# A change to a kernel

A Trainium2 kernel in Tile for eight cores. Each change is traced through the code before it is run; then its result is given, and at the end why.

## The inputs

From the reference program:

~~~python
kernel_name = 'mk_seq_postln_d1_jaxref_r4_3dbb13'
~~~

The reference program's inputs, by name, type and shape, before any split over the cores:

~~~text
L0_attn_u: bfloat16 [2, 2048, 256]
L0_attn_in_proj_w: bfloat16 [256, 1288]
L0_attn_conv_weight: bfloat16 [768, 1, 4]
L0_attn_conv_bias: bfloat16 [768]
L0_attn_dt_bias: bfloat16 [8]
L0_attn_A_log: bfloat16 [8]
L0_attn_D_param: bfloat16 [8]
L0_attn_norm_weight: bfloat16 [512]
L0_attn_out_proj_w: bfloat16 [512, 256]
L0_ffn_Wr: bfloat16 [256, 8]
L0_ffn_W1: bfloat16 [8, 256, 1024]
L0_ffn_b1: bfloat16 [8, 1024]
L0_ffn_W2: bfloat16 [8, 1024, 256]
L0_ffn_b2: bfloat16 [8, 256]
~~~

## The kernel

This version passes the check below. Parts that the changes do not touch are left out, as marked.

~~~python
import concourse.bass as bass
from concourse import mybir
from concourse.libnrt import PhysicalAddress, get_dma_mask_from_physical, logical_to_physical_core_id
from concourse.kernels.custom_comms.operand import DstId, remote_transfer
BF = mybir.dt.bfloat16
F32 = mybir.dt.float32
I16 = mybir.dt.int16
ACT = mybir.ActivationFunctionType
ALU = mybir.AluOpType
AX = mybir.AxisListType
NT = 4
H = 8
E = 8
CAP = 64
LIMIT = 64
NP = 4
EPS = 1e-5
def input_shard_spec():
    return {"L0_attn_u": ("core_a", ("core_b", "hbm"), None)}
def route(arm, dst_rank):
    base = arm.logical - arm.logical % 8
    pd = logical_to_physical_core_id(base + dst_rank, arm.node_id_4, trn_type="TRN2")
    pa = PhysicalAddress.from_phys(pd)
    return DstId(rid=pa.rid, pnc=pa.pnc), get_dma_mask_from_physical(arm.pa.phys, pd)
def pick(mask, taken, n):
    eng = [e for e in range(16) if (mask & ~taken) >> e & 1][:n]
    assert len(eng) == n
    return sum(1 << e for e in eng)
def kernel(tc, ins, outs):
# ... lines 30 to 34 left out
    V, S, G, T = nc.vector, nc.scalar, nc.gpsimd, nc.tensor
    def after(later, earlier, sync=False):
        cls = mybir.DependencyClass.Sync if sync else mybir.DependencyClass.NoSync
        tc.add_manual_dep(later.ins, earlier.ins.name, mybir.DependencyInfo(cls, mybir.DependencyReason.DATA), reason="order")
    from contextlib import ExitStack
    with ExitStack() as top:
        sb = top.enter_context(tc.sbuf_pool(name="sb", bufs=1))
        ps = top.enter_context(tc.psum_pool(name="ps", bufs=4))
        def pa(shape, dt, name):
            return ps.tile(shape, dt, name=name, tag="a", bufs=2)
        def ph_(shape, dt, name):
            return ps.tile(shape, dt, name=name, tag="h", bufs=2)
        def py_(shape, dt, name):
            return ps.tile(shape, dt, name=name, tag="y", bufs=2)
        def pc_(i, shape, dt, name):
            return ps.tile(shape, dt, name=name, tag=f"c{i}", bufs=1)
        turn = [0]
        def pn(shape, dt, name):
            i = turn[0] % 6
            turn[0] += 1
            return (ph_, py_, lambda *x: pc_(0, *x), ph_, py_, lambda *x: pc_(1, *x))[i](shape, dt, name)
        inbox = sb.tile([128, 3, 512], BF, name="inbox")
        tin = sb.tile([128, 2, 4], F32, name="tin")
        halo = sb.tile([3, 256], BF, name="halo")
        every = sb.tile([128, 8, 1024], BF, name="every")
        cc = top.enter_context(tc.collective(replica_groups=[list(range(8))],
                                             shared_outs=[inbox[:], tin[:], halo[:], every[:]], sems=6))
        ut = sb.tile([128, NT, 256], BF, name="ut")
        nc.sync.dma_start(out=ut[:], in_=u.rearrange("b (t p) d -> p (b t) d", p=128))
        w_in = sb.tile([128, 2, 1288], BF, name="w_in", tag="w_in")
        winr = win.rearrange("(k p) c -> p k c", p=128)
        nc.scalar.dma_start(out=w_in[:, :, 512:1288], in_=winr[:, :, 512:1288])
        dtb = sb.tile([128, H], BF, name="dtb")
        nc.sync.dma_start(out=dtb[:], in_=ins["L0_attn_dt_bias"][:].partition_broadcast(128))
        alog = sb.tile([128, H], BF, name="alog")
        nc.sync.dma_start(out=alog[:], in_=ins["L0_attn_A_log"][:].partition_broadcast(128))
        cw = sb.tile([128, 6, 4], BF, name="cw")
        nc.sync.dma_start(out=cw[:], in_=ins["L0_attn_conv_weight"].rearrange("(c p) o k -> p c (o k)", p=128))
        cb_bf = sb.tile([128, 6], BF, name="cb_bf")
        nc.sync.dma_start(out=cb_bf[:], in_=ins["L0_attn_conv_bias"].rearrange("(c p) -> p c", p=128),)
        wr = sb.tile([128, 2, E + 1], BF, name="wr")
# ... lines 76 to 78 left out
        dcol = sb.tile([128, 4], BF, name="dcol")
# ... lines 80 to 82 left out
        w_out = sb.tile([128, 4, 256], BF, name="w_out")
        nc.sync.dma_start(out=w_out[:], in_=wout.rearrange("(c p) d -> p c d", p=128))
        nw = sb.tile([128, 4], BF, name="nw")
        nc.sync.dma_start(out=nw[:], in_=ins["L0_attn_norm_weight"].rearrange("(c p) -> p c", p=128))
        b1r = sb.tile([64, 128], BF, name="b1r")
        nc.sync.dma_start(out=b1r[:], in_=ins["L0_ffn_b1"].rearrange("e (ft f) -> (e ft) f", f=128))
        b2 = sb.tile([E, 256], BF, name="b2")
        nc.sync.dma_start(out=b2[:], in_=ins["L0_ffn_b2"][:, :])
        w1 = sb.tile([128, E, 2, 1024], BF, name="w1")
        w2 = sb.tile([128, E, 8, 256], BF, name="w2")
        def load_w(i, behind=None):
            e = i // 2
            if i % 2 == 0:
                d = nc.sync.dma_start(out=w1[:, e], in_=W1d[e].rearrange("(k p) f -> p k f", p=128))
            else:
                d = nc.sync.dma_start(out=w2[:, e], in_=W2d[e].rearrange("(ft p) d -> p ft d", p=128))
            if behind is not None:
                after(d, behind, sync=True)
        for i in range(4):
            load_w(i)
        ones = sb.tile([128, 512], BF, name="ones")
        V.memset(ones[:], 1.0)
        zer = sb.tile([128, 512], BF, name="zer")
        V.memset(zer[:], 0.0)
        ident = sb.tile([128, 128], BF, name="ident")
        G.affine_select(out=ident[:], in_=ones[:, 0:128], pattern=[[-1, 128]], compare_op=ALU.is_equal, fill=0.0, base=0, channel_multiplier=1)
        le = sb.tile([128, 128], BF, name="le")
        G.affine_select(out=le[:], in_=ones[:, 0:128], pattern=[[1, 128]], compare_op=ALU.is_ge, fill=0.0, base=0, channel_multiplier=-1)
        gt = sb.tile([128, 128], BF, name="gt")
        G.affine_select(out=gt[:], in_=ones[:, 0:128], pattern=[[-1, 128]], compare_op=ALU.is_gt, fill=0.0, base=0, channel_multiplier=1)
        S.preload_act_table_set("natural_log_exp_and_others")
        pw = pa([128, 512], F32, "pw")
        for i in range(9):
            T.matmul(pw[:], lhsT=ones[:, 0:128], rhs=ones[:], start=True, stop=True)
        for arm in tc.SwitchCoreId([mybir.EngineType.Pool], n=512):
            r = arm.logical % 8
            q = r % 4
            dst, mask = route(arm, r - q + (q + 1) % 4)
            cc.remote_dma_fused([remote_transfer(dst_ids=[dst], dma_engine_mask=pick(mask, 0, 1), remote_sem=cc.sems[0].sem,
                                                 src=ut[125:128, NT - 1, :] if q < 3 else zer[0:3, 0:256], dst=halo[:])])
        cc.wait_inc(cc.sems[0], 1, acquire=[halo[:]])
        dgs = sb.tile([128, 3072], BF, name="dgs", tag="dgs")[:].rearrange("p (c i j) -> p c i j", c=6, i=4)
# ... lines 125 to 127 left out
        uT = sb.tile([128, 2, 515], BF, name="uT")
        for k in range(2):
            p = pa([128, 512], BF, "puT")
            for t in range(NT):
                T.transpose(p[:, t * 128:(t + 1) * 128], ut[:, t, k * 128:(k + 1) * 128], ident[:])
            if k == 0:
                V.tensor_copy(uT[:, k, 3:515], p[:])
            else:
                S.copy(uT[:, k, 3:515], p[:])
        xpre = sb.tile([128, 6, 515], BF, name="xpre", tag="xpre")
        xs = sb.tile([128, 6, 512], BF, name="xs")
        order = [4, 5, 0, 1, 2, 3]
        pdt = pa([128, NT, H], F32, "pdt")
        for t in range(NT):
            for k in range(2):
                T.matmul(pdt[:, t, :], lhsT=uT[:, k, 3 + t * 128:3 + (t + 1) * 128], rhs=w_in[:, k, 1280:1288], start=(k == 0), stop=(k == 1))
        sm = lambda nm: sb.tile([128, NT, H], F32, name=nm)
# ... lines 145 to 147 left out
        aexp = sb.tile([128, H], F32, name="aexp")
        S.activation(out=aexp[:], in_=alog[:], func=ACT.Exp)
        S.activation(out=eu[:], in_=nab[:], func=ACT.Exp)
        V.tensor_scalar(out=wv[:], in0=eu[:], scalar1=1.0, scalar2=None, op0=ALU.add)
        S.activation(out=lnw[:], in_=wv[:], func=ACT.Ln)
# ... lines 153 to 160 left out
        dAb = sb.tile([128, 2, NT, H], BF, name="dAb")
# ... lines 162 to 164 left out
        for i, ct in enumerate(order):
# ... lines 166 to 168 left out
            if i % 3 == 2:
                V.tensor_copy(xpre[:, ct, 3:515], p[:])
            else:
                S.copy(xpre[:, ct, 3:515], p[:])
        won = sb.tile([128, 4, 272], BF, name="won")
        woT = sb.tile([128, 2, 512], BF, name="woT", tag="woT")
        for k in range(2):
            p = pn([128, 512], BF, "pwo")
            for ct in range(4):
                T.transpose(p[:, ct * 128:(ct + 1) * 128], w_out[:, ct, k * 128:(k + 1) * 128], ident[:])
            S.copy(woT[:, k, :], p[:])
        ph = pa([128, 2, 4], BF, "ph")
        for k in range(2):
            T.transpose(ph[:, k, 0:3], halo[:, k * 128:(k + 1) * 128], ident[0:3, 0:3])
        V.tensor_copy(uT[:, :, 0:3], ph[:, :, 0:3])
        p3 = pa([128, 6, 4], F32, "p3")
        for ct2 in range(6):
            for k in range(2):
                p3_i = T.matmul(p3[:, ct2, 0:3], lhsT=w_in[:, k, 512 + ct2 * 128:512 + (ct2 + 1) * 128], rhs=uT[:, k, 0:3], start=(k == 0), stop=(k == 1))
        V.tensor_copy(xpre[:, :, 0:3], p3[:, :, 0:3])
        prv = pa([128, 3, NT, H], F32, "prv")
        for j, lhs in enumerate((ones[:, 0:128], gt[:], le[:])):
            for hl in range(2):
                a = T.matmul(prv[:, j].rearrange("p t h -> p (t h)"), lhsT=lhs, rhs=dAb[:, hl].rearrange("p t h -> p (t h)"), start=(hl == 0), stop=(hl == 1))
                after(a, p3_i)
        tt = sb.tile([128, 9, 4], F32, name="tt")
# ... lines 195 to 198 left out
        tmsg = sb.tile([128, 4], F32, name="tmsg")
# ... lines 200 to 202 left out
        nwf = sb.tile([128, 4], F32, name="nwf")
        late = V.tensor_copy(nwf[:], nw[:])
        after(late, dA_i)
        ww = sb.tile([128, 4, E], F32, name="ww")
        uwr = sb.tile([128, NT, E], F32, name="uwr")
        swr = sb.tile([128, E], F32, name="swr")
        def router_weights(behind):
            a = G.tensor_scalar(out=swr[:], in0=ww9[:, 4, 0:E], scalar1=-1.0 / 256, scalar2=None, op0=ALU.mult)
            after(a, behind)
            sw4 = swr[:].unsqueeze(1).to_broadcast([128, 4, E])
            G.tensor_tensor(out=ww[:], in0=ww9[:, 0:4, E:E + 1].to_broadcast([128, 4, E]), in1=sw4, op=ALU.mult)
            G.tensor_tensor(out=ww[:], in0=ww[:], in1=ww9[:, 0:4, 0:E], op=ALU.add)
            G.tensor_tensor(out=ww[:], in0=ww[:], in1=nwf[:].unsqueeze(2).to_broadcast([128, 4, E]), op=ALU.mult)
            G.tensor_copy(won[:, :, 256:264], ww[:])
            G.tensor_tensor(out=won[:, :, 264:272], in0=ww[:], in1=won[:, :, 256:264], op=ALU.subtract)
            G.tensor_tensor(out=uwr[:], in0=u9[:, :, E:E + 1].to_broadcast([128, NT, E]), in1=sw4, op=ALU.mult)
            G.tensor_tensor(out=uwr[:], in0=uwr[:], in1=u9[:, :, 0:E], op=ALU.add)
        mhalf = sb.tile([128, 4], F32, name="mhalf")
        V.memset(mhalf[:], -0.5)
        rank = sb.tile([128, E], F32, name="rank")
        G.iota(rank[:], pattern=[[-1, E]], base=E, channel_multiplier=0, allow_small_or_imprecise_dtypes=True)
        lt = sb.tile([128, 128], BF, name="lt")
        G.affine_select(out=lt[:], in_=ones[:, 0:128], pattern=[[1, 128]], compare_op=ALU.is_gt, fill=0.0, base=0, channel_multiplier=-1)
        iot = sb.tile([128, 512], I16, name="iot")
        G.iota(iot[:], pattern=[[1, 512]], base=0, channel_multiplier=0)
        sbase = sb.tile([128, E], BF, name="sbase")
        G.iota(sbase[:], pattern=[[1, E]], base=0, channel_multiplier=0, allow_small_or_imprecise_dtypes=True)
        late = V.tensor_scalar(out=sbase[:], in0=sbase[:], scalar1=CAP / 128.0, scalar2=None, op0=ALU.mult)
        after(late, dA_i)
        for arm in tc.SwitchCoreId([mybir.EngineType.Pool], n=512):
            r = arm.logical % 8
            q = r % 4
            trs, taken = [], 0
            for k in range(2):
# ... lines 237 to 239 left out
                trs.append(remote_transfer(dst_ids=[dst], dma_engine_mask=m, remote_sem=cc.sems[4].sem,
                                           src=tmsg[:] if q + k + 1 < 4 else zer[:, 0:8].bitcast(F32), dst=tin[:, k, :]))
            cc.remote_dma_fused(trs)
        cc.wait_inc(cc.sems[4], 2, acquire=[tin[:]])
        rev, ecs, wst = (sm(n) for n in ("rev", "ecs", "wst"))
        tde = sb.tile([128, 9, 4], F32, name="tde")
        S.activation(out=rev[:], in_=prv[:, 1], func=ACT.Exp)
# ... lines 247 to 250 left out
        cb = sb.tile([128, 6], F32, name="cb")
        late = V.tensor_copy(cb[:], cb_bf[:])
        after(late, wst_i)
        cwf = sb.tile([128, 4], F32, name="cwf")
        late = V.tensor_copy(cwf[:], cw[:, 3, :])
        after(late, dA_i)
        acc = sb.tile([128, 512], F32, name="acc", tag="M2")
# ... lines 258 to 262 left out
        for c in range(NT):
            Al = sb.tile([128, H, 128], BF, name="Al", tag=f"Al{c}")
# ... lines 265 to 269 left out
        econ = sb.tile([128, 16], F32, name="econ")
        V.memset(econ[:], 2.718281828459045)
        tix = sb.tile([128, 2, 4], F32, name="tix")
# ... lines 273 to 276 left out
        tie = sb.tile([128, 2, 4], F32, name="tie")
        G.tensor_tensor(out=tie[:].rearrange("p k c -> p (k c)"), in0=econ[:, 0:8], in1=tix[:].rearrange("p k c -> p (k c)"), op=ALU.pow)
        din = sb.tile([128, 8, 128], BF, name="din")
        G.affine_select(out=din[:], in_=tie[:].rearrange("p k c -> p (k c)").unsqueeze(2).to_broadcast([128, 8, 128]), pattern=[[0, 8], [-1, 128]],
                        compare_op=ALU.is_equal, fill=0.0, base=0, channel_multiplier=1)
        ddk = sb.tile([128, 6, 4, 128], BF, name="ddk", tag="ddk")
        xt = sb.tile([128, NT, 512], BF, name="xt", tag="xt")
        xdt = sb.tile([128, NT, 512], BF, name="xdt")
        xw = sb.tile([128, NT, 512], BF, name="xw", tag="xw")
        Bt = sb.tile([128, NT, 128], BF, name="Bt")
        SlT = sb.tile([128, 3, 4, 128], BF, name="SlT", tag="SlT")
        Sbf = sb.tile([128, NT, 512], BF, name="Sbf", tag="Sbf")
        msg = sb.tile([128, 4, 128], BF, name="msg")
        gz = sb.tile([128, NT, 512], BF, name="gz")
        with tc.manual_schedule(engines={mybir.EngineType.PE, mybir.EngineType.Activation, mybir.EngineType.DVE}):
            def silu(ct, src, cols=slice(0, 512)):
                a = S.activation(out=xs[:, ct, cols], in_=src, func=ACT.Silu, bias=cb[:, ct:ct + 1])
                after(a, last_exp)
            def conv(ct, cols=(0, 512)):
                p = pn([128, 512], F32, "pcv")
                lo, hi = cols
                for i in range(4):
                    T.matmul(p[:, 0:hi - lo], lhsT=dgs[:, ct, i, :], rhs=xpre[:, ct, lo + i:hi + i], start=(i == 0), stop=(i == 3))
                silu(ct, p[:, 0:hi - lo], slice(lo, hi))
            def diagonals(groups):
                for j in groups:
                    for ct in range(4):
                        V.tensor_scalar(out=ddk[:, j, ct, :], in0=ident[:], scalar1=tde[:, j + 1, ct:ct + 1], scalar2=None, op0=ALU.mult)
# ... lines 305 to 311 left out
            conv(2, (256, 512))
            pb = pa([128, NT, 128], BF, "pb")
            for c in range(NT):
                T.transpose(pb[:, c, :], xs[:, 4, c * 128:(c + 1) * 128], ident[:])
            V.tensor_copy(Bt[:], pb[:])
            pg = pa([128, NT, 128], F32, "pg")
            for c in range(NT):
                T.matmul(pg[:, c, :], lhsT=xs[:, 4, c * 128:(c + 1) * 128], rhs=xs[:, 5, c * 128:(c + 1) * 128], start=True, stop=True)
            Gm = sb.tile([128, NT, 128], BF, name="Gm")
# ... lines 321 to 323 left out
            def tokx(c):
                p = pxs[c] = pn([128, H, 64], BF, "pxT")
                for ct in range(4):
                    T.transpose(p[:, 2 * ct:2 * ct + 2, :].rearrange("p h q -> p (h q)"), xs[:, ct, c * 128:(c + 1) * 128], ident[:])
                last_xw[0] = V.tensor_tensor(out=xw[:, c].rearrange("p (h q) -> p h q", h=H), in0=p[:], in1=wst[:, c].unsqueeze(2).to_broadcast([128, H, 64]), op=ALU.mult)
            def plain(c, copy=S.copy):
                copy(xt[:, c], pxs[c][:].rearrange("p h q -> p (h q)"))
            def local(c):
                p = pn([128, 4, 128], F32, "pslT")
                for ct in range(4):
                    T.matmul(p[:, ct, :], lhsT=xw[:, c, ct * 128:(ct + 1) * 128], rhs=Bt[:, c, :], start=True, stop=True)
                S.copy(SlT[:, c], p[:])
            def zmul(c):
                p = pn([128, 512], F32, "pz")
                for k in range(2):
                    T.matmul(p[:], lhsT=uT[:, k, 3 + c * 128:3 + (c + 1) * 128], rhs=w_in[:, k, 0:512], start=(k == 0), stop=(k == 1))
                return p
# ... lines 341 to 343 left out
            local(0)
            pe = pa([128, 4, 128], F32, "pend")
            pel = {0: 5, 1: 4, 2: 2}
            fin = lambda c: [T.matmul(pe[:, ct, :], lhsT=ddk[:, pel[c], ct, :], rhs=SlT[:, c, ct, :], start=(c == 0 and ct == 0), stop=False, skip_group_check=True) for ct in range(4)]
            local(1)
            plain(1)
# ... lines 350 to 354 left out
            for ct in range(4):
                T.matmul(pe[:, ct, :], lhsT=ddk[:, pel[2], ct, :], rhs=SlT[:, 2, ct, :], start=False, stop=True, skip_group_check=True)
            S.copy(msg[:], pe[:])
            zs_ = [zmul(c) for c in range(2)]
            for c in range(NT):
                last_silu = S.activation(out=gz[:, c, :], in_=zs_[c][:], func=ACT.Silu)
                if c == 1:
                    pww = pa([128, 5, E + 1], F32, "pww")
                    for ct in range(4):
                        for k in range(2):
# ... lines 365 to 367 left out
                    ww9 = sb.tile([128, 5, E + 1], F32, name="ww9")
                    S.copy(ww9[:], pww[:])
                    pu = pa([128, NT, E + 1], F32, "pu")
                    for t in range(NT):
                        for k in range(2):
                            T.matmul(pu[:, t, :], lhsT=uT[:, k, 3 + t * 128:3 + (t + 1) * 128], rhs=wr[:, k, :], start=(k == 0), stop=(k == 1))
                    u9 = sb.tile([128, NT, E + 1], F32, name="u9")
                    S.copy(u9[:], pu[:])
                    b1T = sb.tile([128, 64], F32, name="b1T")
                    pb1 = pa([128, 64], BF, "pb1")
                    T.transpose(pb1[:], b1r[:], ident[0:64, 0:64])
                    S.copy(b1T[:], pb1[:])
                    zs_ += [zmul(2), zmul(3)]
            plain(2, V.tensor_copy)
            plain(3, V.tensor_copy)
            pSs = {}
            def home(c, behind=None):
                p = pSs[c] = pc_(c % 2, [128, 4, 128], F32, "pS")
                for ct in range(4 if c else 0):
                    T.matmul(p[:, ct, :], lhsT=Bt[:, c - 1, :], rhs=xw[:, c - 1, ct * 128:(ct + 1) * 128], start=(ct == 0), stop=False, skip_group_check=True)
                    for c2 in range(c - 1):
                        j = {(0, 2): 0, (1, 3): 1, (0, 3): 3}[(c2, c)]
                        T.matmul(p[:, ct, :], lhsT=SlT[:, c2, ct, :], rhs=ddk[:, j, ct, :], start=False, stop=False, skip_group_check=True)
            home(0)
            home(1)
        dn01 = sb.tile([128, 3072], BF, name="dn01", tag="dgs")[:].rearrange("p (q n) -> p q n", q=24)
        dn = [dn01[:, 0:12], dn01[:, 12:16], dn01[:, 16:20]]
        ecx = sb.tile([128, 3, 4], F32, name="ecx")
        merged = sb.tile([128, 512], BF, name="merged")
        part = sb.tile([128, 2, 512], BF, name="part")
        G.tensor_copy(ecx[:, 0], tde[:, 0])
        last_ecx = G.tensor_tensor(out=ecx[:, 1:3], in0=tie[:], in1=tde[:, 0].unsqueeze(1).to_broadcast([128, 2, 4]), op=ALU.mult)
        def far(i, j):
            for ct in range(4):
                V.tensor_scalar(out=dn[i][:, ct], in0=ident[:], scalar1=tde[:, j, ct:ct + 1], scalar2=None, op0=ALU.mult)
        with tc.manual_schedule(engines={mybir.EngineType.DVE}):
            for q in range(12):
                V.tensor_scalar(out=dn[0][:, q], in0=ident[:], scalar1=ecx[:, q // 4, q % 4:q % 4 + 1], scalar2=None, op0=ALU.mult)
# ... lines 406 to 411 left out
        ddg = sb.tile([128, 4, 128], BF, name="ddg")
        G.affine_select(out=ddg[:], in_=dcol[:].unsqueeze(2).to_broadcast([128, 4, 128]), pattern=[[0, 4], [-1, 128]],
                        compare_op=ALU.is_equal, fill=0.0, base=0, channel_multiplier=1)
        y0 = sb.tile([128, NT, 512], BF, name="y0", tag="y0")
# ... lines 416 to 419 left out
        def decay(c):
            L = Ls[c] = sb.tile([128, H, 128], BF, name="L", tag=f"L{c}")
            for g in range(2):
                p = ph_([128, 4, 128], F32, "pseg")
                for h4 in range(4):
                    T.matmul(p[:, h4, :], lhsT=Als[c][:, g * 4 + h4, :], rhs=le[:], start=True, stop=True)
                a = S.activation(out=L[:, g * 4:(g + 1) * 4, :], in_=p[:], func=ACT.Exp)
                after(a, last_silu)
                last_L[0] = a
        def masked(c, eng):
            M = Ms[c] = sb.tile([128, H, 128], BF, name="M", tag=f"M{c}")
            eng.tensor_tensor(out=M[:], in0=Ls[c][:], in1=Gm[:, c].unsqueeze(1).to_broadcast([128, H, 128]), op=ALU.mult)
        def xdts(c):
            return G.tensor_tensor(out=h8(xdt[:, c]), in0=h8(xt[:, c]), in1=hb(dt[:, c]), op=ALU.mult)
        def within(c, behind=None):
            cs = slice(c * 128, (c + 1) * 128)
            y = Ys[c] = py_([128, 512], F32, "Y")
            for ct in range(4):
                T.matmul(y[:, ct * 128:(ct + 1) * 128], lhsT=xs[:, ct, cs], rhs=ddg[:, ct, :], start=(ct == 0), stop=False, skip_group_check=True)
            for h in range(H):
                a = T.matmul(y[:, h * 64:(h + 1) * 64], lhsT=Ms[c][:, h, :], rhs=xdt[:, c, h * 64:(h + 1) * 64], start=False, stop=False, skip_group_check=True)
                if h == 0 and behind is not None:
                    after(a, behind)
        def merge():
            q4 = lambda ap: ap.rearrange("p (c n) -> p c n", c=4)
            for k in range(2):
                G.tensor_tensor(out=q4(part[:, k]), in0=q4(inbox[:, k + 1]), in1=tie[:, k].unsqueeze(2).to_broadcast([128, 4, 128]), op=ALU.mult)
            G.tensor_tensor(out=merged[:], in0=part[:, 0], in1=part[:, 1], op=ALU.add)
            G.tensor_tensor(out=merged[:], in0=merged[:], in1=inbox[:, 0], op=ALU.add)
        def arrive(c):
            p = pSs[c]
            for ct in range(4):
                cs = slice(ct * 128, (ct + 1) * 128)
                if c >= 2:
                    T.matmul(p[:, ct, :], lhsT=merged[:, cs], rhs=dn[c - 1][:, ct], start=False, stop=True, skip_group_check=True)
                for k in range(0 if c >= 2 else 3):
                    d = dn[0][:, 4 * k + ct, :] if c else (din[:, (k - 1) * 4 + ct, :] if k else ident[:])
                    T.matmul(p[:, ct, :], lhsT=inbox[:, k, cs], rhs=d, start=(c == 0 and ct == 0 and k == 0), stop=(k == 2), skip_group_check=True)
        def keep(c, copy):
            copy(Sbf[:, c], pSs[c][:].rearrange("p c n -> p (c n)"))
        def before(c):
            yos[c] = (pa if c < 2 else ph_)([128, 512], F32, "yo")
            T.matmul(yos[c][:], lhsT=xs[:, 5, c * 128:(c + 1) * 128], rhs=Sbf[:, c], start=True, stop=True)
        def scaled_before(c):
            V.tensor_tensor(out=h8(y0[:, c]), in0=h8(yos[c][:]), in1=hb(ecs[:, c]), op=ALU.mult)
        def close(c):
            T.matmul(Ys[c][:], lhsT=ident[:], rhs=y0[:, c], start=False, stop=True, skip_group_check=True)
        def gated(c):
            V.tensor_tensor(out=yg[:, c, 0:512], in0=Ys[c][:], in1=gz[:, c], op=ALU.mult)
        xdts(0)
        xdts(1)
        for arm in tc.SwitchCoreId([mybir.EngineType.Pool], n=512):
            r = arm.logical % 8
            q = r % 4
            trs, taken = [], 0
            for k in range(3):
# ... lines 476 to 478 left out
                trs.append(remote_transfer(dst_ids=[dst], dma_engine_mask=m, remote_sem=cc.sems[1].sem,
                                           src=msg[:].rearrange("p c n -> p (c n)") if q + k + 1 < 4 else zer[:], dst=inbox[:, k, :]))
            cc.remote_dma_fused(trs)
        cc.wait_inc(cc.sems[1], 15, acquire=[inbox[:]])
        xdts(2)
        last_xdt = xdts(3)
        mark = sb.tile([128, 8], BF, name="mark")
# ... lines 486 to 489 left out
        yg = sb.tile([128, 6, 515], BF, name="yg", tag="xpre")
        def idle(n):
            p = pa([128, 512], F32, "pw")
            for i in range(n):
                T.matmul(p[:], lhsT=ones[:, 0:128], rhs=ones[:], start=True, stop=True)
        with tc.manual_schedule(engines={mybir.EngineType.PE, mybir.EngineType.Activation, mybir.EngineType.DVE}):
            decay(0)
            arrive(0)
            keep(0, V.tensor_copy)
            decay(1)
            arrive(1)
            keep(1, S.copy)
            before(0)
            masked(0, V)
# ... lines 504 to 515 left out
        ygT = sb.tile([128, 2, 1288], BF, name="ygT", tag="w_in")[:].rearrange("p a b -> p (a b)")[:, 0:2048].rearrange("p (t c n) -> p t c n", t=NT, c=4)
        x1 = sb.tile([128, NT, 256], F32, name="x1", tag="xt")
        x1h = sb.tile([128, NT, 256], BF, name="x1h", tag="woT")
        f1 = lambda nm, *d: sb.tile([128, *d], F32, name=nm)
        ss, rinv, nmr, nm2, mx, zs, pmax, sx, slot = (f1(n, NT) for n in ("ss", "rinv", "nmr", "nm2", "mx", "zs", "pmax", "sx", "slot"))
        mv = f1("mv", NT, 2)
        lg, df, ex, sc, tmp = (f1(n, NT, E) for n in ("lg", "df", "ex", "sc", "tmp"))
        oh = sb.tile([128, NT, E], BF, name="oh")
        sqj, sqv = (sb.tile([128, 512], BF, name=n) for n in ("sqj", "sqv"))
        P = [sb.tile([128, 2, 512], BF, name="P", tag=f"Al{i}") for i in range(2)]
        PT = [sb.tile([128, NP, 256], BF, name="PT", tag=f"M{i}") for i in range(2)]
        xe = sb.tile([128, 3072], BF, name="xe", tag="dgs")[:, 0:2048].rearrange("p (k e a s) -> p k e a s", k=2, e=E, a=2)
        last_po = [None]
        def busy(n, behind):
            p = ph_([128, 512], F32, "pw")
            for i in range(n):
                a = T.matmul(p[:], lhsT=ones[:, 0:128], rhs=ones[:], start=True, stop=True)
                after(a, behind, sync=(i == 0))
                after(a, last_po[0])
        def chain(hf):
# ... lines 536 to 539 left out
            for c in (2 * hf, 2 * hf + 1):
                pt = (pa if hf else ph_)([128, 4, 128], BF, "ptT")
                for ct in range(4):
                    T.transpose(pt[:, ct, :], yg[:, c, ct * 128:(ct + 1) * 128], ident[:])
                a = S.copy(ygT[:, c], pt[:])
                if c % 2 == 0:
                    S.activation(out=sqj[:], in_=yg[:, c, 0:512], func=ACT.Square, accum_out=ss[:, c:c + 1])
                else:
                    V.scalar_tensor_tensor(out=sqv[:], in0=yg[:, c, 0:512], scalar=1.0, in1=yg[:, c, 0:512], op0=ALU.mult, op1=ALU.mult, accum_out=ss[:, c:c + 1])
            V.tensor_scalar(out=rinv[:, hs], in0=ss[:, hs], scalar1=1.0 / 512, scalar2=EPS, op0=ALU.mult, op1=ALU.add)
# ... lines 550 to 554 left out
            for c in (2 * hf, 2 * hf + 1):
                po = pa([128, 272], F32, "po")
                pos.append(po)
                for ct in range(4):
                    T.matmul(po[:, 0:264], lhsT=ygT[:, c, ct], rhs=won[:, ct, 0:264], start=(ct == 0), stop=False, skip_group_check=True)
                    last_po[0] = T.matmul(po[:, 256:264], lhsT=ygT[:, c, ct], rhs=won[:, ct, 264:272], start=False, stop=(ct == 3), skip_group_check=True)
            if hf == 0:
                decay(3)
                b = S.preload_act_table_set("gelu_and_others")
                if b is not None:
                    after(b, last_L[0])
            def projected(c):
                po = pos[c % 2]
                r = sb.tile([128, 256], F32, name="r", tag=f"r{c}")
                rs.append(r)
                V.scalar_tensor_tensor(out=lg[:, c, :], in0=po[:, 256:264], scalar=rinv[:, c:c + 1], in1=uwr[:, c, :], op0=ALU.mult, op1=ALU.add)
                return V.scalar_tensor_tensor(out=r[:], in0=po[:, 0:256], scalar=rinv[:, c:c + 1], in1=ut[:, c, :], op0=ALU.mult, op1=ALU.add)
            def stats(c):
                st = sb.tile([128, 6], F32, name="st", tag=f"st{c}")
                V.bn_stats(out=st[:], in_=rs[c % 2][:])
                return st
            c0, c1 = 2 * hf, 2 * hf + 1
            projected(c0)
            st0 = stats(c0)
            projected(c1)
            V.tensor_reduce(out=mx[:, hs], in_=lg[:, hs], axis=AX.X, op=ALU.max)
            V.bn_aggr(out=mv[:, c0, :], in_=st0[:])
            for c in (c0, c1):
                V.scalar_tensor_tensor(out=sc[:, c], in0=lg[:, c], scalar=mx[:, c:c + 1], in1=rank[:], op0=ALU.is_equal, op1=ALU.mult)
            st1 = stats(c1)
            V.tensor_reduce(out=sx[:, hs], in_=sc[:, hs], axis=AX.X, op=ALU.max)
            V.bn_aggr(out=mv[:, c1, :], in_=st1[:])
            a = V.tensor_tensor(out=oh[:, hs], in0=sc[:, hs], in1=B3(sx[:, hs]), op=ALU.is_equal)
            V.tensor_scalar(out=mv[:, hs, 1], in0=mv[:, hs, 1], scalar1=EPS, scalar2=None, op0=ALU.add)
            V.tensor_scalar(out=nmr[:, hs], in0=mv[:, hs, 0], scalar1=-1.0, scalar2=None, op0=ALU.mult)
            G.tensor_tensor(out=mv[:, hs, 1], in0=mv[:, hs, 1], in1=mhalf[:, 0:2], op=ALU.pow)
            G.tensor_tensor(out=nmr[:, hs], in0=nmr[:, hs], in1=mv[:, hs, 1], op=ALU.mult)
            if hf == 0:
                home(2)
                arrive(2)
                keep(2, S.copy)
                within(2)
            yield
            ppos = pa([128, 2, E], F32, "ppos")
            T.matmul(ppos[:, 0, :], lhsT=ones[:, 0:128], rhs=sbase[:], start=True, stop=False, skip_group_check=True)
            T.matmul(ppos[:, 1, :], lhsT=ones[:, 0:128], rhs=sbase[:], start=False, stop=False, skip_group_check=True)
            T.matmul(ppos[:, 0, :], lhsT=lt[:], rhs=oh[:, 2 * hf, :], start=False, stop=False, skip_group_check=True)
            T.matmul(ppos[:, 1, :], lhsT=ones[:, 0:128], rhs=oh[:, 2 * hf, :], start=False, stop=False, skip_group_check=True)
            b = T.matmul(ppos[:, 1, :], lhsT=lt[:], rhs=oh[:, 2 * hf + 1, :], start=False, stop=True, skip_group_check=True)
            if hf == 0:
                home(3)
                arrive(3)
                before(2)
            V.tensor_tensor(out=tmp[:, hs], in0=ppos[:], in1=oh[:, hs], op=ALU.mult)
            V.tensor_reduce(out=slot[:, hs], in_=tmp[:, hs], axis=AX.X, op=ALU.add)
            for j in range(2):
                t = 2 * hf + j
                V.tensor_scalar(out=P[hf][:, j, :], in0=iot[:], scalar1=slot[:, t:t + 1], scalar2=None, op0=ALU.is_equal)
            S.activation(out=x1h[:, c0, :], in_=rs[0][:], func=ACT.Identity, scale=mv[:, c0, 1:2], bias=nmr[:, c0:c0 + 1])
            V.tensor_scalar(out=x1h[:, c1, :], in0=rs[1][:], scalar1=mv[:, c1, 1:2], scalar2=nmr[:, c1:c1 + 1], op0=ALU.mult, op1=ALU.add)
            if hf == 0:
                masked(3, V)
            for j in range(2):
                c = 2 * hf + j
                G.tensor_scalar(out=x1[:, c, :], in0=rs[j][:], scalar1=mv[:, c, 1:2], scalar2=nmr[:, c:c + 1], op0=ALU.mult, op1=ALU.add)
            yield
        def prob(hf):
            hs = slice(2 * hf, 2 * hf + 2)
            V.tensor_tensor(out=df[:, hs], in0=lg[:, hs], in1=mx[:, hs].unsqueeze(2).to_broadcast([128, 2, E]), op=ALU.subtract)
            V.tensor_tensor(out=df[:, hs], in0=df[:, hs], in1=mv[:, hs, 1].unsqueeze(2).to_broadcast([128, 2, E]), op=ALU.mult)
            a = S.activation(out=ex[:, hs], in_=df[:, hs], func=ACT.Tanh, scale=0.5)
            after(a, last_L[0])
            V.tensor_scalar(out=sc[:, hs], in0=ex[:, hs], scalar1=-1.0, scalar2=1.0, op0=ALU.mult, op1=ALU.add)
            V.reciprocal(out=sc[:, hs], in_=sc[:, hs])
            V.scalar_tensor_tensor(out=ex[:, hs], in0=ex[:, hs], scalar=1.0, in1=sc[:, hs], op0=ALU.add, op1=ALU.mult)
            V.tensor_reduce(out=zs[:, hs], in_=ex[:, hs], axis=AX.X, op=ALU.add)
            V.reciprocal(out=pmax[:, hs], in_=zs[:, hs])
        def gather(hf):
            for k in range(2):
                p = pa([128, 512], F32, "pgx")
                for j in range(2):
                    a = T.matmul(p[:], lhsT=x1h[:, 2 * hf + j, k * 128:(k + 1) * 128], rhs=P[hf][:, j, :], start=(j == 0), stop=(j == 1))
                (V.tensor_copy if k == 0 and hf == 1 else S.copy)(xe[:, k, :, hf, :], p[:].rearrange("p (e s) -> p e s", e=E))
            return a
        ohT = [sb.tile([E, 2, 128], BF, name="ohT", tag=f"ohT{i}") for i in range(2)]
        def turned(hf):
            p = (ph_ if hf else lambda *x: pc_(1, *x))([E, 2, 128], BF, "poh")
            for j in range(2):
                T.transpose(p[:, j, :], oh[:, 2 * hf + j, :], ident[:])
            S.copy(ohT[hf][:], p[:])
            for j in range(2):
                p = pa([128, NP, 128], BF, "pPT")
                for i in range(NP):
                    T.transpose(p[:, i, :], P[hf][:, j, i * 128:(i + 1) * 128], ident[:])
                V.tensor_copy(PT[hf][:, :, j * 128:(j + 1) * 128], p[:])
        pcs = [None, None]
        most = sb.tile([128, 2], F32, name="most")
        many = sb.tile([128, 1], mybir.dt.int32, name="many")
        def crowd():
            p = pa([128, 2, E], F32, "pcrowd")
            for hf in range(2):
                for j in range(2):
                    T.matmul(p[:, hf], lhsT=ones[:, 0:128], rhs=oh[:, 2 * hf + j, :], start=(j == 0), stop=(j == 1))
            V.tensor_reduce(out=most[:, 0:1], in_=p[:].rearrange("p a e -> p (a e)"), axis=AX.X, op=ALU.max)
            V.tensor_scalar(out=many[:], in0=most[:, 0:1], scalar1=float(LIMIT), scalar2=None, op0=ALU.is_gt)
        def loaded():
            return nc.values_load(many[0:1, 0:1], min_val=0, max_val=1, skip_runtime_bounds_check_because="it is the result of a comparison")
        def dense():
            xT = sb.tile([128, 6, 4, 128], BF, name="xT", tag="ddk")[:].rearrange("p a b c -> p (a b c)")[:, 0:1024].rearrange("p (k n) -> p k n", k=2)
            hd = sb.tile([128, 6, 515], BF, name="hd", tag="xpre")[:].rearrange("p a b -> p (a b)")[:, 0:2048].rearrange("p (f n) -> p f n", f=4)
            wgt = sb.tile([128, E, NT], F32, name="wgt")
            V.tensor_tensor(out=wgt[:].rearrange("p e t -> p t e"), in0=oh[:], in1=pmax[:].unsqueeze(2).to_broadcast([128, NT, E]), op=ALU.mult)
            for k in range(2):
                p = pa([128, 512], BF, "pxe")
                for t in range(NT):
                    T.transpose(p[:, t * 128:(t + 1) * 128], x1h[:, t, k * 128:(k + 1) * 128], ident[:])
                S.copy(xT[:, k, :], p[:])
            b1h = b1T[:].rearrange("p (e f) -> p e f", e=E)
            with tc.For_i(0, E, 1) as i:
                for h in range(2):
                    for f in range(4):
                        p = pa([128, 512], F32, "pud")
                        ft = 4 * h + f
                        for k in range(2):
                            T.matmul(p[:], lhsT=w1[:, bass.ds(i, 1), k, ft * 128:(ft + 1) * 128].rearrange("p o j -> p (o j)"), rhs=xT[:, k, :], start=(k == 0), stop=(k == 1))
                        S.activation(out=hd[:, f, :], in_=p[:], func=ACT.Gelu, bias=b1h[:, bass.ds(i, 1), ft])
                    for hf in range(2):
                        p = py_([128, 2, 256], F32, "pdd")
                        for j in range(2):
                            t = 2 * hf + j
                            for f in range(4):
                                T.matmul(p[:, j, :], lhsT=hd[:, f, t * 128:(t + 1) * 128], rhs=w2[:, bass.ds(i, 1), 4 * h + f, :].rearrange("p o d -> p (o d)"), start=(f == 0), stop=(f == 3))
                        for j in range(2):
                            t = 2 * hf + j
                            V.scalar_tensor_tensor(out=x1[:, t, :], in0=p[:, j, :], scalar=wgt[:, bass.ds(i, 1), t], in1=x1[:, t, :], op0=ALU.mult, op1=ALU.add)
            for hf in range(2):
                p = py_([128, 2, 256], F32, "pdb")
                for j in range(2):
                    T.matmul(p[:, j, :], lhsT=ohT[hf][:, j, :], rhs=b2[:], start=True, stop=True)
                for j in range(2):
                    t = 2 * hf + j
                    V.scalar_tensor_tensor(out=x1[:, t, :], in0=p[:, j, :], scalar=pmax[:, t:t + 1], in1=x1[:, t, :], op0=ALU.mult, op1=ALU.add)
            V.tensor_scalar(out=pmax[:], in0=pmax[:], scalar1=0.0, scalar2=None, op0=ALU.mult)
        steps = [(e, (hf,)) for hf in range(2) for e in range(E)]
        hTs, yts, yes = {}, {}, {}
        units = [0]
        def unit(e, hfs, fts, on_pe):
            u = units[0]
            units[0] += 1
            nf, w = len(fts), CAP * len(hfs)
            f0 = e * 8 + fts[0]
            p = (pa if u > 4 and u % 2 == 0 else ph_)([128, nf, w], F32, "ph")
            if on_pe:
                T.matmul(p[:], lhsT=b1r[:], rhs=ident[0:64, f0:f0 + nf].unsqueeze(2).to_broadcast([64, nf, w]), start=True, stop=False, skip_group_check=True)
            for i, ft in enumerate(fts):
                for k in range(2):
                    rhs = xe[:, k, e].rearrange("p a s -> p (a s)") if len(hfs) == 2 else xe[:, k, e, hfs[0], :]
                    T.matmul(p[:, i, :], lhsT=w1[:, e, k, ft * 128:(ft + 1) * 128], rhs=rhs, start=(not on_pe and k == 0), stop=(k == 1 and (i == nf - 1 or not on_pe)), skip_group_check=True)
            src = p
            if not on_pe:
                src = sb.tile([128, nf, w], F32, name="hb", tag=f"L{2 + u % 2}")
                V.tensor_tensor(out=src[:], in0=p[:], in1=b1T[:, f0:f0 + nf].unsqueeze(2).to_broadcast([128, nf, w]), op=ALU.add)
            hT = sb.tile([128, nf, w], BF, name="hT", tag=f"hT{u % 4}")
            a = S.activation(out=hT[:], in_=src[:], func=ACT.Gelu)
            after(a, last_L[0])
            return [hT[:, i, :] for i in range(nf)]
        def up(n):
            e, hfs = steps[n]
            on_pe = n < 4 or n == len(steps) - 1
            if len(hfs) == 1:
                hTs[n] = unit(e, hfs, range(8), on_pe)
            else:
                hTs[n] = unit(e, hfs, range(4), on_pe) + unit(e, hfs, range(4, 8), on_pe)
        def down(n):
            e, hfs = steps[n]
            na, i, j = len(hfs), n // 2, n % 2
            if j == 0:
                yts[i] = py_([128, 512], F32, "pyt")
            y2 = yts[i][:, 0:256 * na].rearrange("p (k e s) -> p k e s", k=2, e=2)
            for k in range(2):
                for ft in range(8):
                    T.matmul(y2[:, k, j, :], lhsT=w2[:, e, ft, k * 128:(k + 1) * 128], rhs=hTs[n][ft], start=(ft == 0), stop=(ft == 7), skip_group_check=True)
            if j == 1:
                yT = yes[i] = sb.tile([128, 1024], BF, name="yT", tag=f"L{i % 2}")[:, 0:256 * na].rearrange("p (k a e s) -> p k a e s", k=2, a=na, e=2)
                if na == 1:
                    (V.tensor_copy if hfs[0] else S.copy)(yT[:, :, 0], y2)
                else:
                    for k in range(2):
                        V.tensor_copy(yT[:, k].rearrange("p a e s -> p e a s"), y2[:, k].rearrange("p e (a s) -> p e a s", a=2))
        def flip(i):
            hfs = steps[2 * i][1]
            na = len(hfs)
            tr = yts[i][:, 256:384].bitcast(BF) if na == 1 else py_([128, 512], BF, "ptr")[:]
            for a in range(na):
                for k in range(2):
                    T.transpose(tr[:, (2 * a + k) * 128:(2 * a + k + 1) * 128], yes[i][:, k, a].rearrange("p e s -> p (e s)"), ident[:])
            ye = sb.tile([128, 1024], BF, name="ye", tag=f"M{2 + i % 2}")
            S.copy(ye[:, 0:256 * na], tr)
            yes[i] = {hf: ye[:, 256 * a:256 * (a + 1)] for a, hf in enumerate(hfs)}
        def combine(i):
            e, hfs = steps[2 * i]
            for hf in hfs:
                first, last = i % NP == 0, i % NP == NP - 1
                if first:
                    pcs[hf] = pc_(hf, [128, 2, 256], F32, "pc")
                    for j in range(2):
                        T.matmul(pcs[hf][:, j, :], lhsT=ohT[hf][:, j, :], rhs=b2[:], start=(j == 0), stop=False, skip_group_check=True)
                for j in range(2):
                    T.matmul(pcs[hf][:, j, :], lhsT=PT[hf][:, e // 2, j * 128:(j + 1) * 128], rhs=yes[i][hf], start=False, stop=last, skip_group_check=True)
        ot = every[:, 0].rearrange("p (t d) -> p t d", t=NT)
        mv2 = sb.tile([128, NT, 2], F32, name="mv2")
        def final(ts):
            vs = {}
            def total(t):
                v = vs[t] = sb.tile([128, 256], F32, name="v", tag=f"r{t}")
                V.scalar_tensor_tensor(out=v[:], in0=pcs[t // 2][:, t % 2, :], scalar=pmax[:, t:t + 1], in1=x1[:, t, :], op0=ALU.mult, op1=ALU.add)
            def stats(t):
                st = vs[t, 0] = sb.tile([128, 6], F32, name="st2", tag=f"st{t}")
                V.bn_stats(out=st[:], in_=vs[t][:])
            def spread(t):
                V.bn_aggr(out=mv2[:, t, :], in_=vs[t, 0][:])
                V.tensor_scalar(out=mv2[:, t, 1:2], in0=mv2[:, t, 1:2], scalar1=EPS, scalar2=None, op0=ALU.add)
                G.tensor_tensor(out=mv2[:, t, 1:2], in0=mv2[:, t, 1:2], in1=mhalf[:, 0:1], op=ALU.pow)
            def scaled(t):
                V.tensor_scalar(out=ot[:, t, :], in0=vs[t][:], scalar1=mv2[:, t, 0:1], scalar2=mv2[:, t, 1:2], op0=ALU.subtract, op1=ALU.mult)
            t, t2 = ts
            with tc.manual_schedule(engines={mybir.EngineType.DVE}):
                total(t)
                stats(t)
                spread(t)
                total(t2)
                stats(t2)
                scaled(t)
                spread(t2)
                scaled(t2)
        o = out[:, :, :].rearrange("b (q t p) d -> p (b q) t d", p=128, t=NT)
        ev = every[:].rearrange("p r (t d) -> p r t d", t=NT)
        def collect(ts, sem, engs):
            n = len(ts)
            cols = slice(ts[0] * 256, (ts[0] + n) * 256)
            for arm in tc.SwitchCoreId(engs, n=512):
                r = arm.logical % 8
                dst, mask = route(arm, 0)
                if r > 0:
                    cc.remote_dma_fused([remote_transfer(dst_ids=[dst], dma_engine_mask=mask, remote_sem=cc.sems[sem].sem,
                                                         src=ot[:, ts[0]:ts[0] + n, :].rearrange("p t d -> p (t d)"), dst=every[:, r, cols])])
                else:
                    k = 0
                    for r2 in range(1, 8):
                        ps2 = logical_to_physical_core_id(arm.logical + r2, arm.node_id_4, trn_type="TRN2")
                        k += bin(get_dma_mask_from_physical(ps2, arm.pa.phys)).count("1")
                    cc.wait_inc(cc.sems[sem], k, acquire=[every[:, 1:8, cols]])
                    for t in ts:
                        nc.sync.dma_start(out=o[:, :, t], in_=ev[:, :, t])
        with tc.manual_schedule(engines={mybir.EngineType.PE, mybir.EngineType.DVE}):
            for _ in chain(0):
                pass
            scaled_before(2)
            gather(0)
            keep(3, S.copy)
            before(3)
            close(2)
            gated(2)
            scaled_before(3)
            within(3)
            up(0)
            close(3)
            gated(3)
            second = chain(1)
            next(second)
            up(1)
            turned(0)
            down(0)
            next(second)
            up(2)
            down(1)
            up(3)
            flip(0)
            down(2)
            next(second)
            combine(0)
            down(3)
            gather(1)
            flip(1)
            prob(0)
            combine(1)
            crowd()
        ns = len(steps)
        for n in range(4, ns + 2):
            if n < ns:
                up(n)
            if n >= 7 and n % 2 == 1:
                flip((n - 3) // 2)
            if 5 <= n <= ns:
                down(n - 1)
            if n >= 7 and n % 2 == 1:
                combine((n - 3) // 2)
            if n == 6:
                turned(1)
                prob(1)
            if n == 7:
                full = loaded()
            if n == 9:
                with tc.If(full > 0):
                    dense()
                final((0, 1))
            if n == 11:
                collect((0, 1), 2, [mybir.EngineType.Pool, mybir.EngineType.SP])
        final((2, 3))
        collect((2,), 3, [mybir.EngineType.Pool, mybir.EngineType.SP])
        collect((3,), 5, [mybir.EngineType.Pool, mybir.EngineType.SP])
~~~

## The check

Each version is built for the chip and then run in the instruction-level simulator with its race detector on. The run must end, and the outputs must be finite and agree with the reference within bounds. A version can fail by a data race, a semaphore race, a deadlock, NaN or inf, wrong values, a read of memory that it has not written, or a refusal by the build. The simulator fills memory that was never written with NaN and refuses most reads of bytes that still belong to an earlier tile. Tile gives a tile its slot at its first write; tiles of one tag take their slots in the order in which the code first writes them, while other ready work may be reordered; a deadlock over slots is found when the kernel is built. The race detector takes semaphore waits and drains, with what follows from them, as order. Queue order serves between TensorE's matmuls and transposes, except in the row-tile case below; on another engine it does not order a compute instruction's write after an earlier compute instruction's read, whatever the distance. It also counts as data races, when nothing orders them, two engines on one PSUM bank and 32-partition quadrant, reads included; two matmuls from different row tiles of one tiling mode into one bank and quadrant; and two Pool instructions in which different Q7 cores both read or both write the same 16 partitions, the cores being counted from each operand's start partition. A wait on an engine's compute instruction covers its earlier compute instructions. Most reads of SBUF or PSUM bytes last written under another tensor's name are refused, padding included.

## Change 1, to the kernel above

~~~diff
--- before.py
+++ after.py
@@ -778,7 +778,7 @@
             def scaled(t):
                 V.tensor_scalar(out=ot[:, t, :], in0=vs[t][:], scalar1=mv2[:, t, 0:1], scalar2=mv2[:, t, 1:2], op0=ALU.subtract, op1=ALU.mult)
             t, t2 = ts
-            with tc.manual_schedule(engines={mybir.EngineType.DVE}):
+            def whole():
                 total(t)
                 stats(t)
                 spread(t)
@@ -787,6 +787,11 @@
                 scaled(t)
                 spread(t2)
                 scaled(t2)
+            if t == 0:
+                whole()
+            else:
+                with tc.manual_schedule(engines={mybir.EngineType.DVE}):
+                    whole()
         o = out[:, :, :].rearrange("b (q t p) d -> p (b q) t d", p=128, t=NT)
         ev = every[:].rearrange("p r (t d) -> p r t d", t=NT)
         def collect(ts, sem, engs):
@@ -840,26 +845,37 @@
             combine(1)
             crowd()
         ns = len(steps)
-        for n in range(4, ns + 2):
+        def step(n):
             if n < ns:
                 up(n)
-            if n >= 7 and n % 2 == 1:
-                flip((n - 3) // 2)
-            if 5 <= n <= ns:
-                down(n - 1)
-            if n >= 7 and n % 2 == 1:
-                combine((n - 3) // 2)
+            if n >= 8 and n % 2 == 0:
+                flip((n - 4) // 2)
+            if 6 <= n <= ns + 1:
+                down(n - 2)
+            if n >= 8 and n % 2 == 0:
+                combine((n - 4) // 2)
             if n == 6:
                 turned(1)
                 prob(1)
-            if n == 7:
-                full = loaded()
-            if n == 9:
-                with tc.If(full > 0):
-                    dense()
-                final((0, 1))
-            if n == 11:
-                collect((0, 1), 2, [mybir.EngineType.Pool, mybir.EngineType.SP])
+        every3 = {mybir.EngineType.PE, mybir.EngineType.DVE, mybir.EngineType.Activation}
+        with tc.manual_schedule(engines=every3):
+            for n in range(4, 9):
+                step(n)
+        full = loaded()
+        with tc.manual_schedule(engines=every3):
+            for n in range(9, 11):
+                step(n)
+        with tc.If(full > 0):
+            dense()
+        with tc.manual_schedule(engines=every3):
+            step(11)
+            final((0, 1))
+            for n in range(12, 14):
+                step(n)
+        collect((0, 1), 2, [mybir.EngineType.Pool, mybir.EngineType.SP])
+        with tc.manual_schedule(engines=every3):
+            for n in range(14, ns + 3):
+                step(n)
         final((2, 3))
         collect((2,), 3, [mybir.EngineType.Pool, mybir.EngineType.SP])
         collect((3,), 5, [mybir.EngineType.Pool, mybir.EngineType.SP])
~~~

### Trace

1. The diff, hunk by hunk.
   - `final`: the DVE sequence becomes `whole()`. It runs bare for `t == 0` and inside its own DVE `manual_schedule` otherwise. It touches tiles `v` (tags r0 to r3), `st2` (st0 to st3), `mv2` and `ot`, and reads `pcs` (tags c0, c1).
   - The loop body becomes `step(n)`. `down` lags `up` by two instead of one, and `flip`/`combine` move to even n from 8. Among others it touches tags hT0 to hT3, L0 to L3, M2, M3 and PSUM tags a, h, y, c0, c1.
   - The steps run in manual blocks for PE, DVE and Activation, covering 4–8, 9–10, 11–13 with `final((0, 1))`, and 14–18.
   - `loaded()` sits after step 8, the `If` with `dense()` after step 10, and `collect((0, 1), ...)` after step 13.

2. Coverage of the indices. `steps` has 8 experts by 2 halves, so ns = 16. The earlier block did up 0..3, down 0..3, flip 0, 1 and combine 0, 1. The new ups run at n = 4..15, giving up(4) to up(15). `6 <= n <= ns + 1` gives down(4) at n = 6 through down(15) at n = 17. Even n from 8 to 18 gives (n-4)//2 = 2..7 for flip and combine. The last range is `range(14, ns + 3)`, that is 14..18, so flip(7) and combine(7) run. Every unit is done once.

3. Does each reader follow its writer in code order?
   - At n = 6, down(4) reads hTs[4] from n = 4.
   - At n = 8, flip(2) reads `yes[2]`, which down(5) wrote at n = 7 (j == 1).
   - At n = 12, flip(4) reads what down(9) wrote at n = 11.
   - At n = 18, flip(7) reads what down(15) wrote at n = 17.
   - `combine(i)` follows `flip(i)` in the same step, and `flip` replaces `yes[i]` by the dictionary that `combine` indexes. down(6), between them at n = 8, starts yts[3] and leaves yes[2] alone.

4. Slots of hT. The tag is `hT{u % 4}` with one buffer, and u equals n. up(n) needs down(n-4) finished, and that is issued at step n-2. For n = 4 and 5 the readers are down(0) and down(1), from the earlier block. For n = 8 it is down(4) at step 6. For n = 15 it is down(11) at step 13. Three of the four slots are occupied at most after an `up`, so the longer lag fits.

5. Slots of the other SBUF tags. `hb` uses L2 or L3, and its Gelu is issued in the same `up`. L2 and L3 formerly held decay tiles consumed by `masked` before `within`; part of that is left out, but masked(3) is printed in chain(0). `yT` uses `L{i % 2}`: yT(2) at n = 7 follows flip(0), and yT(4) at n = 11 follows flip(2) at n = 8. `ye` uses `M{2 + i % 2}`: ye(4) at n = 12 follows combine(2) at n = 8. Releases precede allocations in code order everywhere.

6. PSUM tag y, two banks. yts[i] lives from down(2i) to the S.copy of flip(i). yts[2] starts at n = 6 after yts[0] and yts[1] were flipped. yts[3] starts at n = 8, after flip(2) in the same step. At most one is held across a step boundary here. `flip` puts its transposes at fp32 columns 256:384 of that same bank, and they depend on yT, which depends on the copy of `y2`. The Trainium skill says a 2-byte transpose clears the bank's bits. No accumulation is open in that bank then, since both j groups were complete.

7. Tags a, h, c0 and c1. up(n) takes bank a for even n above 4 and h otherwise; each tile is read by the bias add or the Gelu in its own `up`. `turned(1)` at n = 6 takes one h tile and two a tiles, each copied out at once. pcs[0] in c0 opened in combine(0) and closes in combine(3) at n = 10, with nothing else asking for c0. pcs[1] in c1 opens in combine(4) at n = 12, after `turned(0)` copied its c1 tile. It is last written by combine(7) at n = 18, before `final((2, 3))`.

8. Can three manual engines form a cycle? Manual order is the printed order on PE, DVE and Activation. From steps 3 to 7, every data edge and every slot release runs from earlier code to later code, so following the code satisfies all three queues. The Pool `pow` in `spread` lies between DVE's add and `scaled`; it reads `mv2` already written and `mhalf`. DVE's wait for it in `scaled(t)` therefore waits on an instruction with no later DVE prerequisite. No cycle arises.

9. The moved register load. `many` is written by `crowd()`, in the earlier block, under that name. `full = loaded()` follows step 8, and its only use is the `If` after step 10. The read is of written memory.

10. The dense branch. It reads `oh`, `x1h`, `pmax`, `ohT` and `x1`. `prob(1)` and `turned(1)` ran at n = 6, and chain(1) was exhausted earlier. Does it starve for banks? After step 10, yts[4] is live from down(8), leaving one y bank for `pdd` and `pdb`. These are used one after another, each read by DVE before the next. Before the change, down(8) had also run when the branch stood at n == 9, so the count is unchanged. Both a banks are free once the adds of up(10) are done. hT1 and hT2 are live across the branch, and `dense` names neither. Its tiles xT (ddk) and hd (xpre) replace diagonals and `yg`, whose printed readers precede.

11. Does the correction still meet the right consumers? `dense` adds into `x1` and zeroes all of `pmax`. `final((0, 1))` stands after it, and so does `final((2, 3))`. combine(4) to combine(7) do not read `pmax`. The result for either value of `full` is that of the old order.

12. `final((0, 1))` after step 11. It reads pcs[0], whose last matmul (`stop=last`, i = 3) is at n = 10. `t` is 0, so `whole()` runs under the outer manual block without nesting; `t` is 2 for the other call, which is outside any block. Tags r0 and r1 wait for the Pool writes of `x1`. DVE reads bank c0 while TensorE later uses c1, which is a different bank.

13. `collect((0, 1), ...)` after step 13. Is `ot[:, 0:2]` complete? `scaled(t)` and `scaled(t2)` write it earlier in the code, and the transfer reads it under `ot`. Semaphores 2, 3 and 5 each keep one `collect`, and the count `k` is unchanged. The switch names Pool and SP only, so it does not cut the manual order of the other engines. The later collect columns are disjoint.

14. Operands. No new instruction form, shape or dtype appears; only order and grouping change. `step`, `every3` and `whole` use names already bound, and `every3` does not hide `every`.

15. Weighing. No fault was found. The riskiest places are the slots under the wider lag and the branch between manual blocks. The first is closed by `tag=f"hT{u % 4}"` with down(n-4) issued at step n-2. The second is closed by only yts[4] holding tag y there. What remains is how the builder treats several manual blocks around an `If`, which the printed lines do not show to be harmful. The forecast is a pass.

Verdict before the run: it passes the check (chance of passing: 85 in 100).

### Result

The version deadlocked.

~~~text
concourse.bass_interp.DeadlockException: Deadlock detected!
Tile pdd_3054 (needed by I-3009, BassTileConditionalBlock from kernel.py::868) is waiting for a slot of tag 'y' of pool 'ps' (bufs=2); only 1 of that tag's slots is held (by pyt_2989), but this control-flow block can't start until as many are free as its body uses.
If the tiles on a line above must be live at the same time, raise bufs= for their tag or give some of them another tag.
Core 0, ins I-3167, InstTensorScalarPtr from kernel.py::770 deadlocked waiting for instruction I-3124, InstTensorScalarPtr from kernel.py::697 to complete in instruction I-3167
Core 0, ins I-3167, InstTensorScalarPtr from kernel.py::770 deadlocked waiting for instruction I-3117, InstTensorScalarPtr from kernel.py::696 to complete in instruction I-3167
Core 0, ins I-3169, InstBNStats from kernel.py::773 deadlocked waiting for instruction I-3167, InstTensorScalarPtr from kernel.py::770 to complete in instruction I-3169
Core 0, ins I-3170, InstBNStatsAggregate from kernel.py::775 deadlocked waiting for instruction I-3169, InstBNStats from kernel.py::773 to complete in instruction I-3170
Core 0, ins I-3171, InstTensorScalarPtr from kernel.py::776 deadlocked waiting for instruction I-3170, InstBNStatsAggregate from kernel.py::775 to complete in instruction I-3171
Core 0, ins I-3172, InstTensorTensor from kernel.py::777 deadlocked waiting for instruction I-3171, InstTensorScalarPtr from kernel.py::776 to complete in instruction I-3172
Core 0, ins I-3172, InstTensorTensor from kernel.py::777 deadlocked waiting for instruction I-3170, InstBNStatsAggregate from kernel.py::775 to complete in instruction I-3172
Core 0, ins I-3174, InstTensorScalarPtr from kernel.py::770 deadlocked waiting for instruction I-3118, InstTensorScalarPtr from kernel.py::696 to complete in instruction I-3174
[cut]
~~~

## Trying a fix

The `If` block (line 868) needs both slots of tag `y` free before it starts, for `pdd` and `pdb`; `pyt_2989` holds one. It is `yts[4]`, opened by `down(8)` in step 10 and released only by `flip(4)`'s `S.copy` in step 12. The new manual blocks put that flip behind `up(12)`. Its PSUM tile of tag `a` comes after the branch's tiles of that tag, and its bias add follows `final((0, 1))` on DVE. There `total` (I-3167, I-3174, line 770) waits for dense's `x1` adds (I-3117, I-3118, line 696) and `pmax` reset (I-3124, line 697), closing the circle. The list is cut. The old loop left `flip(4)` free to run ahead. A repair must leave no `y` tile open at the branch: put it after `flip(3)`, before `down(8)`.

~~~diff
--- before.py
+++ after.py
@@ -864,9 +864,12 @@
         full = loaded()
         with tc.manual_schedule(engines=every3):
-            for n in range(9, 11):
-                step(n)
+            step(9)
+            up(10)
+            flip(3)
+            combine(3)
         with tc.If(full > 0):
             dense()
         with tc.manual_schedule(engines=every3):
+            down(8)
             step(11)
             final((0, 1))
~~~

`flip(3)` releases `yts[3]` before the branch, and `yts[4]` starts only after it, so both `y` slots come free from earlier work. The units still run once each with the lag of two; hT0, hT1 and hT2 stay live across the branch, and `up(11)` takes hT3, freed by `down(7)`. `combine(3)` needs only `flip(3)` and still precedes `final((0, 1))`. A second fault hidden behind the manual blocks, such as another slot or a race, is the remaining risk. Chance of passing: 84 in 100.

The patched version passed the check.

The pass confirms that the branch can start when both `y` slots are released before it, so the patch cures the fault; it was not run on a chip. It gives up placing `down(8)` before the branch, so `combine(3)` now stands ahead of `down(8)`. "A repair must leave no `y` tile open" is too strong: by the rule in the message, one tile shared by the `py_` sites of `dense()` would fit the free slot. Moving `combine(3)` was not tested alone.

## Why change 1 failed

By the rule in the message, this control-flow block starts only when as many slots of tag `y` are free as its body uses, here both (bufs=2). Here `yts[4]`, opened before it, counts against that until its last reader is done. Before the change `yts[4]` was open at the `If` too, but in steps 9 to 11 only the DVE sequence inside `final((0, 1))` had a manual order, so `down(9)` and `flip(4)` could be placed before the block.

On a chip. The build stops while the instructions are being ordered, so no program exists and nothing reaches a chip.

The trace in hindsight. Step 10 reached the place and closed it wrongly: "leaving one y bank for `pdd` and `pdb`. These are used one after another, each read by DVE before the next." It assumed that this conditional block can start with only one `y` slot free. It also said "the count is unchanged": the count was, but the freedom to run `flip(4)` ahead of the `If` had gone.

Step 8 is false as well: "every slot release runs from earlier code to later code". The block before loop step 11 waits for a release that stands in loop step 12, so "No cycle arises" fails with it. Counting `py_` in `dense()` against `bufs=2` with `yts[4]` open, then following the manual order from the block to `flip(4)`, would have shown it, given the rule that this block waits for both `y` slots before it starts.

Step 15 repeated the error by treating the single live `yts[4]` as the line that closes the risk. The index count of step 2 and the hT count of step 4 hold.

To carry over. When manual order is laid around an `If`, set the slots its body uses per tag against those still held when it starts, and check that whatever frees the held ones is not ordered behind the block or behind anything that must wait for it, such as a consumer of its result.
